# A change to a kernel

A Trainium2 kernel in raw Bass. Each change is traced through the code before it is run; then its result is given, and at the end why.

## The inputs

From the reference program:

~~~python
kernel_name = 'mk_prb_d1_jaxref_r8_3e673c'
~~~

The reference program's inputs, by name, type and shape:

~~~text
L0_attn_x: float32 [8, 512, 128]
L0_attn_ln_g: float32 [128]
L0_attn_ln_b: float32 [128]
L0_attn_combine_w: float32 [128, 256]
L0_attn_combine_b: float32 [128]
L0_attn_f_in_w: float32 [512, 128]
L0_attn_f_conv_w: float32 [256, 4]
L0_attn_f_conv_b: float32 [256]
L0_attn_f_x_w: float32 [40, 256]
L0_attn_f_dt_w: float32 [256, 8]
L0_attn_f_dt_b: float32 [256]
L0_attn_f_A_log: float32 [256, 16]
L0_attn_f_D: float32 [256]
L0_attn_f_out_w: float32 [128, 256]
L0_attn_b_in_w: float32 [512, 128]
L0_attn_b_conv_w: float32 [256, 4]
L0_attn_b_conv_b: float32 [256]
L0_attn_b_x_w: float32 [40, 256]
L0_attn_b_dt_w: float32 [256, 8]
L0_attn_b_dt_b: float32 [256]
L0_attn_b_A_log: float32 [256, 16]
L0_attn_b_D: float32 [256]
L0_attn_b_out_w: float32 [128, 256]
L0_ffn_router_w: float32 [8, 128]
L0_ffn_gate_w: float32 [8, 352, 128]
L0_ffn_up_w: float32 [8, 352, 128]
L0_ffn_down_w: float32 [8, 128, 352]
~~~

## The kernel

This version passes the check below. Parts that the changes do not touch are left out, as marked.

~~~python
import concourse.bass as bass
from concourse import mybir
from contextlib import ExitStack
F32 = mybir.dt.float32
I32 = mybir.dt.int32
U32 = mybir.dt.uint32
ALU = mybir.AluOpType
ACT = mybir.ActivationFunctionType
AX_X = mybir.AxisListType.X
P = 128
NB, L, H = 8, 512, 128
KB = L // P
NBLK = NB * KB
DI, DS, DR, NTAP = 256, 16, 8, 4
NDBC = DR + 2 * DS
G, DD = 4, 32
R = DS // G
J = DI // DD
RH = 2
NSTEP = J * R // RH
UNITS = 2 * NB
E, IF, IFP = 8, 352, 384
NCH = IFP // P
NTILE = NBLK + E - 1
EPS = 1e-5
LAST = UNITS * NSTEP
NP, NR = 3, 5
NA, NH = 4, 13
LEAD = 2
LATE = 2
CLEAR = 3
WARM, WARM_PAUSE = 16, 4
GATHER_ORDER = (0, 1, 2, 3, 6, 4, 5, 7)
NW, ND = 2, 2
SILU_SET, EXP_SET = "silu_and_others", "natural_log_exp_and_others"
GATE_ON_DVE = (3, 4, 5, 2 * UNITS - 1)
C_ON_DVE = (41, 56, 180, 217, 226, LAST - 1)
C_ID, C_TRI, C_SEL, C_IOTA, C_THR, C_NOTFIRST, C_TILE = 0, 128, 256, 288, 296, 328, 584
C_SPREAD = C_TILE + NTILE
C_END = C_SPREAD + 4 * P
NCOL = 14
def front_step(v, even, odd):
    return NSTEP * v + (odd if v % 2 and v > 1 else even)
def fronts(m, even, odd):
    return [v for v in range(1, UNITS) if front_step(v, even, odd) == m]
def turns(m, k):
    return [b for b in range(1, NB) if NSTEP * 2 * b + k == m]
def ln_step(c, part):
    return (0, 3, 6, 9, 13, 15, 18, 21)[c] + (-3, 0, 2, 3, 3, 4, 5)[part]
def norms(m, part):
    return [c for c in range(NB) if ln_step(c, part) == m]
R0 = ln_step(NB - 1, 6) + 1
F0 = R0 + 29
G0 = F0 + 7 * NTILE // 2 + 14
def tiles_at(m, k, more=0):
    return [n for n in range(NTILE + more) if F0 + 7 * n // 2 + k == m]
def gates_at(m, k):
    return [n for n in tiles_at(m, k) if n % 2 or n == NTILE - 1]
def gather_step(b):
    return G0 + 4 * GATHER_ORDER.index(b)
def gathers(m, k):
    return [b for b in range(NB) if gather_step(b) + k == m]
def out_step(b, k):
    s0 = NSTEP * (2 * b + 1)
    if b < NB - 1:
        return s0 + NSTEP + (12, 12, 12, 12, 10, 13, 13, 12)[k]
    return s0 + (8, 9, 17, 21, 4, 22, 25, 17)[k]
STEPS = max(LAST + 6, out_step(NB - 1, 6) + 1, gather_step(NB - 1) + 10)
def place(s):
    return s // 4, s % 2, (s // 2) % 2
def c_on_pool(m):
    return m + 1 - sum(x <= m for x in C_ON_DVE)
def gates_on_dve(i):
    return sum(x <= i for x in GATE_ON_DVE)
def gates_on_pool(i):
    return i + 1 - gates_on_dve(i)
def c_on_dve(m):
    return sum(x <= m for x in C_ON_DVE)
def mamba_moe_kernel(nc, x, in_wT, conv_wT, x_wT, dt_wT, A_log, out_w, comb_wT, comb_b,
                     col_vectors, router_wT, gate_up, down, consts, out):
    ctx = ExitStack()
    with ctx:
        def sb(name, shape, dt=F32):
            return ctx.enter_context(nc.sbuf_tensor(name, shape, dt))
        def sem(name):
            return ctx.enter_context(nc.semaphore(name))
        def sems(name, n):
            return [sem(f"{name}{i}") for i in range(n)]
        def dram(name, shape, dt=F32):
            return nc.dram_tensor(name, shape, dt, kind="Internal").ap()
        xn_d = dram("xn_scratch", (NBLK * P, H))
        attn_d = dram("attn_scratch", (NBLK * P, H))
        sorted_d = dram("sorted_tokens", (NTILE * P, H))
        ffn_d = dram("sorted_ffn", (NTILE * P, H))
        dbc_d = dram("dbc_scratch", (2, NDBC, L))
        def by_batch(t, b):
            return t.rearrange("(b k p) h -> b p k h", b=NB, p=P)[b]
        cst = sb("cst", [P, C_END])
        ones = sb("ones", [P, P])
        w_in = sb("w_in", [P, 2, NTAP + 1, DI])
        w_x = sb("w_x", [P, 2, 2, NDBC])
        w_dt = sb("w_dt", [DR, 2, DI])
# ... lines 103 to 139 left out
        late_in = (xn[:, :, :], attn_in[:, 0, :, :])
        logits = sb("logits", [P, NBLK, E])
        pos_u = sb("pos_u", [P, NBLK], U32)
        ej_i = sb("ej_i", [P, NTILE], I32)
        small = sb("small", [P, 64])
        def bank(name):
            return ctx.enter_context(nc.psum_tensor(name, [P, 512], F32))
        Y, F, M = bank("y"), bank("front"), bank("moe")
        in_b = ctx.enter_context(nc.psum_tensor("in_b", [P, R + 1, L], F32))
        ident = cst[:, C_ID:C_ID + P]
        tri = cst[:, C_TRI:C_TRI + P]
        sel = cst[:, C_SEL:C_SEL + DD]
        def spread(j):
            return cst[:, C_SPREAD + j % 4 * P:C_SPREAD + (j % 4 + 1) * P]
        cwb = C_rep[:, 1, :, :].rearrange("p b c -> p (b c)").rearrange("p (d k c) -> p d k c", d=2, k=NTAP)
        inw_t = B_rep[:, 1, :, :].rearrange("p b c -> p (b c)")[:, 0:2 * 2 * DI].rearrange("p (d c) -> p d c", d=2)
# ... lines 156 to 159 left out
        def conv_bias(d, h):
            return cols[:, 2 * d + h:2 * d + h + 1]
        def dt_bias(d, h):
            return cols[:, 4 + 2 * d + h:5 + 2 * d + h]
        def rows_of(b):
            return gu_w[:, b % 2, :, :].rearrange("p a c -> p (a c)")[:, 0:KB * H].rearrange("p (k h) -> p k h", h=H)
        def scratch(i, n=NBLK * E):
            return gu_w[:, i // 3, :, :].rearrange("p a b -> p (a b)")[:, (i % 3) * 256:(i % 3) * 256 + n]
        in_front, in_back, in_w, in_out, in_all_x = sem("in_front"), sem("in_back"), sem("in_w"), sem("in_out"), sem("in_all_x")
# ... lines 169 to 187 left out
        pe_route, pe_xs, pe_gate, pe_up, pe_down = sem("pe_route"), sem("pe_xs"), sem("pe_gate"), sem("pe_up"), sem("pe_down")
        act_xnT, act_logits, act_xpad = sem("act_xnT"), sem("act_logits"), sem("act_xpad")
        act_rstd, act_xn, act_xn2 = sem("act_rstd"), sem("act_xn"), sem("act_xn2")
        act_xin, act_xi, act_z, act_zs = sem("act_xin"), sem("act_xi"), sem("act_z"), sem("act_zs")
# ... lines 192 to 195 left out
        act_xsT, act_ys = sem("act_xsT"), sem("act_ys")
        act_route, act_fin = sem("act_route"), sem("act_fin")
        act_y, act_up, act_out = sem("act_y"), sem("act_up"), sem("act_out")
        dve_const, dve_win, dve_diag, dve_wout = sem("dve_const"), sem("dve_win"), sem("dve_diag"), sem("dve_wout")
# ... lines 200 to 206 left out
        N_ONE, N_POS, N_TILE_EXPERT = 5, 19, 21
        def wait_delta(e, v, h):
            if v == 0 and h == 0:
                e.wait_ge(dve_delta, 1)
            else:
                e.wait_ge(pool_delta, 2 * v + h)
        def wait_du(e, v, h):
            if v == 0 and h == 0:
                e.wait_ge(dve_du, 1)
            else:
                e.wait_ge(pool_du, 2 * v + h)
        def wait_gated(e, i):
            if i in GATE_ON_DVE:
                e.wait_ge(dve_gated, gates_on_dve(i))
            else:
                e.wait_ge(pool_gated, gates_on_pool(i))
        def wait_bc(e, v):
            if v == 0:
                for h in range(2):
                    e.wait_ge(in_half[h], 16)
            e.wait_ge(in_bc[v % 2], 32 * (v // 2 + 1) - (16 if v % 2 == 0 else 0))
        def du_slot(v, h):
            return 1 + v % 2 if h else 0
        def wait_c(e, m):
            e.wait_ge(pool_C, c_on_pool(m))
            if c_on_dve(m):
                e.wait_ge(dve_C, c_on_dve(m))
        def wait_pair(e, q):
            if q == 0:
                e.wait_ge(act_first, 2)
            else:
                e.wait_ge(in_pair[q % NP], 32 * ((q - 1) // NP + 1 if q % NP else q // NP))
        def sync_program(e):
# ... lines 240 to 243 left out
            e.dma_start(inw_t[:, 0, :], in_wT[:, 0, :]).then_inc(in_front, 16)
            e.dma_start(flat_cwb[:, 0:n], conv_wT[0:n].unsqueeze(0).broadcast_to([P, n])).then_inc(in_front, 16)
            e.dma_start(cols[:, 0:NCOL], col_vectors).then_inc(in_front, 16)
            e.dma_start(w_x[:, :, :, :], x_wT).then_inc(in_w, 16)
            e.dma_start(w_dt[:, :, :], dt_wT).then_inc(in_w, 16)
            e.dma_start(A_sb[:, :, :, :], A_log).then_inc(in_w, 16)
            e.dma_start(x_rest, x[KB * P:, :].rearrange("(n p) h -> p n h", p=P)).then_inc(in_all_x, 16)
            e.dma_start(cst[:, P:], consts[:, P:]).then_inc(in_back, 16)
            e.dma_start(outw_t, out_w).then_inc(in_out, 16)
            e.dma_start(combw_t, comb_wT).then_inc(in_out, 16)
            e.dma_start(rw[:, :], router_wT).then_inc(in_out, 16)
            e.dma_start(comb_bias[:, :], comb_b).then_inc(in_out, 16)
            e.dma_start(inw_t[:, 1, :], in_wT[:, 1, :]).then_inc(in_back, 16)
            e.dma_start(flat_cwb[:, n:], conv_wT[n:].unsqueeze(0).broadcast_to([P, n])).then_inc(in_back, 16)
            def store_norm(c):
                e.wait_ge(act_xn, c + 1)
                e.dma_start(by_batch(xn_d, c), xn[:, :, :]).then_inc(out_xn, 16)
            def load_again(b):
                e.wait_ge(pe_x_turned, b)
                e.dma_start(xn2[:, :, :], by_batch(x, b)).then_inc(in_again, 16)
            def store_dbc(v):
                e.wait_ge(act_dbc, v + 1)
                if v >= 2:
                    wait_bc(e, v - 2)
                e.dma_start(dbc_d[v % 2], dbc).then_inc(out_dbc, 16)
            def load_bc(v):
# ... lines 270 to 273 left out
                if v >= 2:
                    e.wait_ge(dve_mult, NSTEP * (v - 1))
                    wait_c(e, NSTEP * (v - 1) - 1)
                if v == 0:
                    for h in range(2):
# ... lines 279 to 282 left out
                for dst, row in ((B_rep, DR), (C_rep, DR + DS))[0 if v else 1:]:
                    e.dma_start(dst[:, k, :, :].rearrange("p r t -> p (r t)"),
                                dbc_d[k, row:row + DS, :].rearrange("(g r) t -> g (r t)", g=G)
                                .unsqueeze(0).broadcast_to([DD, G, R * L])).then_inc(in_bc[k], 16)
            def load_pair(v, p):
                q = 4 * v + p
                wait_delta(e, v, p // 2)
                for j in range(2):
                    if 2 * q + j >= NR:
                        e.wait_ge(act_decay, 2 * (2 * q + j - NR) + 2)
                    c = (2 * p + j) % 4 * DD
                    e.dma_start(delta_rep[:, (2 * q + j) % NR, :], tmpA[c:c + DD, p // 2, :]
                                .unsqueeze(1).broadcast_to([DD, G, L])).then_inc(in_pair[q % NP], 16)
            store_dbc(0)
            load_bc(0)
# ... lines 298 to 300 left out
            def clear_sorted(n):
                w = min(KB, NTILE - n)
                if n == 0:
                    e.wait_ge(pool_zero, 1)
                e.dma_start(flat[:, n:n + w, :],
                            up_f[:, :, :].rearrange("p a c -> p (a c)")[:, 0:w * H].rearrange(
                                "p (n h) -> p n h", h=H)).then_inc(out_clear, 16)
            for m in range(STEPS):
# ... lines 309 to 344 left out
                for c in range(NB):
                    if R0 + 5 + 20 * c // 8 == m:
                        e.wait_ge(out_xn, 16 * (c + 1))
                        if c >= 2:
# ... lines 349 to 389 left out
        def tensor_program(e):
            def turn_xn(c):
                e.wait_ge(act_xn, c + 1)
                if c == 0:
                    e.wait_ge(act_z, 2)
                else:
                    e.wait_ge(act_logits, c)
                for k in range(KB):
                    i = e.transpose(M[:, k * P:(k + 1) * P], xn[:, k, :], ident)
                i.then_inc(pe_xn_turned, 1)
            def router(c):
                e.wait_ge(act_xnT, c + 1)
                for k in range(KB):
                    i = e.matmul(M[:, k * E:(k + 1) * E], xnT[:, k * P:(k + 1) * P], rw[:, :], start=True, stop=True)
                i.then_inc(pe_logits, 1)
            def turn_x(b):
                e.wait_ge(act_xn2, b + 1)
                if b == 0:
                    e.wait_ge(dve_xn2, 1)
                    e.wait_ge(in_front, 64)
                else:
                    e.wait_ge(act_z, 2 * (2 * b - 1) + 2)
                    if b >= 2:
                        e.wait_ge(act_out, b - 1)
                for k in range(KB):
                    i = e.transpose(F[:, k * P:(k + 1) * P], xn2[:, k, :], ident)
                i.then_inc(pe_x_turned, 1)
            def in_proj(v, h, part):
                b, d = divmod(v, 2)
                if part:
                    pass
                elif h and not v:
                    e.wait_ge(dve_win, 2)
                elif h:
                    e.wait_ge(act_xin, 2 * v - 1)
                elif d == 0 and h == 0:
                    e.wait_ge(act_xpad, b + 1)
                    if v == 0:
                        e.wait_ge(dve_win, 1)
                elif v:
                    if v == 1:
                        e.wait_ge(pool_win, 2)
                    e.wait_ge(act_z, 2 * (v - 1) + 2)
                for k in range(2 * part, 2 * part + 2):
                    at = k if d == 0 else 2 * (NTAP - 1) - k
                    i = e.matmul((M if v == 0 and h else F)[:, :], w_in[:, d, k, h * P:(h + 1) * P], xpad[:, at:at + L],
                                 start=(k == 0), stop=(k == NTAP - 1))
                if part:
                    i.then_inc(pe_in, 1)
            def z_proj(v, h):
                b, d = divmod(v, 2)
                if v == 0:
                    e.wait_ge(dve_win, 3)
                    e.wait_ge(act_first, h + 1)
                elif h:
                    e.wait_ge(act_z, 2 * v + 1)
                else:
                    e.wait_ge(act_dt, 2 * v + 2)
                e.matmul((M if v == 0 and h else F)[:, :], w_in[:, d, NTAP, h * P:(h + 1) * P], xpad[:, 3:3 + L],
                         start=True, stop=True).then_inc(pe_z, 1)
            def x_proj(v):
                d = v % 2
                if v == 0:
                    e.wait_ge(in_w, 48)
                for h in range(2):
                    e.wait_ge(act_xi, 2 * v + h + 1)
                    i = e.matmul(F[0:NDBC, :], w_x[:, d, h, :], xi[:, v % 2, h, :], start=(h == 0), stop=(h == 1))
                i.then_inc(pe_dbc, 1)
            def dt_proj(v, h):
                d = v % 2
                if h and v:
                    e.wait_ge(act_dt, 2 * v + 1)
                else:
                    e.wait_ge(act_dbc, v + 1)
                e.matmul((M if v == 0 and h else F)[:, :], w_dt[:, d, h * P:(h + 1) * P], dbc[0:DR, :], start=True, stop=True).then_inc(pe_dt, 1)
            def spread_du(v, j):
                wait_du(e, v, j // 4)
                if J * v + j >= 2:
                    e.wait_ge(dve_scan, 2 * (J * v + j - 1))
                e.matmul(in_b[:, 2 + 2 * (j % 2), :], spread(j), du[:, du_slot(v, j // 4), :],
                         start=True, stop=True).then_inc(pe_du, 1)
            def first_pair(j):
                e.wait_ge(in_back, 48)
                wait_delta(e, 0, 0)
                e.wait_ge(act_dt, j + 1)
                e.matmul((F, M)[j][:, :], spread(j), tmpA[:, 0, :], start=True, stop=True).then_inc(pe_first, 1)
            def first_skip():
                e.wait_ge(dve_diag, 1)
                e.wait_ge(dve_wout, 1)
                e.matmul(Y[:, :], diag_D[:, 0, :], xi[:, 0, 0, :], start=True, stop=False,
                         skip_group_check=True).then_inc(pe_skip, 1)
            def skip(i):
                u, h = divmod(i, 2)
                if i - 1 in GATE_ON_DVE:
                    wait_gated(e, i - 1)
                else:
                    e.wait_ge(act_y, gates_on_pool(i - 1))
                e.wait_ge(act_xi, i + 1)
                e.wait_ge(dve_diag, 4)
                e.matmul(Y[:, :], diag_D[:, 2 * (u % 2) + h, :], xi[:, u % 2, h, :], start=True, stop=False,
                         skip_group_check=True).then_inc(pe_skip, 1)
            def sum_states(u, h, rh, groups=(0, 1, 2, 3), signal=True):
                m = NSTEP * u + 8 * h
                wait_c(e, m + 2 * groups[-1] + rh)
                for r in range(RH):
                    for c in groups:
                        i = e.matmul(Y[c * DD:(c + 1) * DD, :], sel, hs[:, (m + 2 * c + rh) % NH, r * L:(r + 1) * L],
                                     start=False, stop=(rh == 1 and r == RH - 1), skip_group_check=True)
                if signal:
                    i.then_inc(pe_y, 1)
            def bias_mm(b):
                if b < NB - 1:
                    e.wait_ge(act_z, 2 * (2 * b + 3) + 2)
                else:
                    e.wait_ge(act_out, NB - 1)
                if b == 0:
                    e.wait_ge(dve_const, 1)
                e.matmul(F[:, :].rearrange("p (k h) -> p k h", k=KB), ones[0:1, :],
                         comb_bias[:, :].unsqueeze(1).broadcast_to([1, KB, H]),
                         start=True, stop=False, skip_group_check=True)
            def residual_mm(b):
                e.wait_ge(act_base, b + 1)
                e.matmul(F[:, :], ident, x_in[:, :, :].rearrange("p k h -> p (k h)"),
                         start=False, stop=False, skip_group_check=True).then_inc(pe_base, 1)
            def experts_mm(b):
                e.wait_ge(in_late[b - (NB - LATE)], 64)
                e.matmul(F[:, :], ident, late_in[b - (NB - LATE)].rearrange("p k h -> p (k h)"),
                         start=False, stop=False, skip_group_check=True).then_inc(pe_late, 1)
            def final_mm(b):
                if b:
                    e.wait_ge(act_fin, b)
                else:
                    e.wait_ge(act_ys, NTILE)
                    e.wait_ge(act_up, NTILE)
                e.wait_ge(in_attn[b % 2], 16 * (b // 2 + 1))
                e.matmul(M[:, :], ident, attn_in[:, b % 2, :, :].rearrange("p k h -> p (k h)"), start=True, stop=False)
                e.wait_ge(in_gather[b % 2], 64 * (b // 2 + 1))
                e.matmul(M[:, :], ident, rows_of(b).rearrange("p k h -> p (k h)"),
                         start=False, stop=True).then_inc(pe_fin, 1)
            def out_mm(b, q):
                wait_gated(e, 4 * b + q)
                for k in range(KB):
                    i = e.matmul(F[:, k * H:(k + 1) * H], yg[:, q // 2, q % 2, k * P:(k + 1) * P],
                                 w_out[:, q // 2, q % 2, :], start=False, stop=(q == 3), skip_group_check=True)
                i.then_inc(pe_out, 1)
            e.wait_ge(dve_const, 1)
            for _ in range(WARM):
                e.matmul(F[:, 0:P], ones[:, :], ones[:, :], start=True, stop=True)
            turn_x(0)
            in_proj(0, 0, 0)
            in_proj(0, 0, 1)
            in_proj(0, 1, 0)
            in_proj(0, 1, 1)
            x_proj(0)
            dt_proj(0, 0)
            dt_proj(0, 1)
            e.wait_ge(in_out, 64)
            for d in range(2):
                for h in range(2):
                    i = e.matmul(Y[:, (2 * d + h) * H:(2 * d + h + 1) * H], outw_t[:, d, h * P:(h + 1) * P],
                                 combw_t[:, d, :], start=True, stop=True)
            i.then_inc(pe_wout, 1)
            for _ in range(WARM_PAUSE):
                e.matmul(in_b[:, 0, 0:P], ones[:, :], ones[:, :], start=True, stop=True)
            first_pair(0)
            spread_du(0, 0)
            first_pair(1)
            first_skip()
            for m in range(STEPS):
                u, s = divmod(m, NSTEP)
                for i in range(1, 2 * UNITS):
                    if 8 * i + 8 == m:
                        skip(i)
                if m == 0:
                    z_proj(0, 0)
                    z_proj(0, 1)
                for v in fronts(m, -16, -16):
                    if v > 1:
                        in_proj(v, 0, 0)
                for v in fronts(m, -15, -15):
                    if v == 1:
                        in_proj(v, 0, 0)
                    in_proj(v, 0, 1)
                for v in fronts(m, -14, -14):
                    in_proj(v, 1, 0)
                for v in fronts(m, -13, -13):
                    in_proj(v, 1, 1)
                if m >= 12 and m - 12 < LAST - 8 and (m - 12) % 8 == 0:
                    u2, s2 = divmod(m - 12, NSTEP)
                    sum_states(u2, s2 // 8, 0)
                for v in fronts(m, -10, -11):
                    x_proj(v)
                for b in turns(m, -18):
                    turn_x(b)
                if m % 2 and m + 1 < LAST:
                    v, k = divmod(m + 1, NSTEP)
                    spread_du(v, k // 2)
                for n in tiles_at(m, 8):
                    w = n % NW
                    e.wait_ge(act_xsT, n + 1)
                    if n:
                        e.wait_ge(act_up, n)
                    if n >= 3:
                        e.wait_ge(act_ys, n - 2)
                    e.wait_ge(in_expert[w], 16 * (n // NW + 1))
                    for c in range(NCH):
                        i = e.matmul(M[:, c * P:(c + 1) * P], gu_w[:, w, 0, c * P:(c + 1) * P], xsT[:, n % 2, :],
                                     start=True, stop=True)
                    i.then_inc(pe_gate, 1)
                    if n + 1 < NTILE:
                        e.wait_ge(in_xs[(n + 1) % 2], 16 * ((n + 1) // 2 + 1))
                        e.transpose(M[:, IFP:IFP + P], xs[:, (n + 1) % 2, :], ident).then_inc(pe_xs, 1)
                for c in norms(m, 4):
                    turn_xn(c)
                for n in tiles_at(m, 10, 2):
                    e.wait_ge(act_gate, min(n + 1, NTILE))
                    e.wait_ge(act_xsT, min(n + 2, NTILE))
                    if n >= NTILE:
                        e.wait_ge(act_up, NTILE)
                        e.wait_ge(act_ys, n - 2)
                    if n >= 2:
                        e.wait_ge(pool_acted, n - 1)
                        e.wait_ge(in_down[(n - 2) % ND], 16 * ((n - 2) // ND + 1))
                    for c in range(NCH if n >= 2 else 0):
                        i = e.matmul(M[:, IFP:IFP + H], th_f[:, (n - 2) % 3, c * P:(c + 1) * P],
                                     dn_w[:, (n - 2) % ND, c, :], start=(c == 0), stop=(c == NCH - 1))
                    if n >= 2:
                        i.then_inc(pe_down, 1)
                    for c in range(NCH if n < NTILE else 0):
                        i = e.matmul(M[:, c * P:(c + 1) * P], gu_w[:, n % NW, 1, c * P:(c + 1) * P], xsT[:, n % 2, :],
                                     start=True, stop=True)
                    if n < NTILE:
                        i.then_inc(pe_up, 1)
                for b in gathers(m, 7):
                    if b < NB - LATE:
                        final_mm(b)
                if m >= 13 and m - 13 < LAST - 8 and (m - 13) % 8 == 0:
                    u2, s2 = divmod(m - 13, NSTEP)
                    sum_states(u2, s2 // 8, 1)
                for b in range(NB):
                    if out_step(b, 4) == m:
                        bias_mm(b)
                    if out_step(b, 4) + (1 if b < NB - 1 else 0) == m:
                        residual_mm(b)
                for v in fronts(m, -8, -8):
                    z_proj(v, 0)
                for v in fronts(m, -7, -7):
                    z_proj(v, 1)
                for b in range(NB):
                    if b >= NB - LATE and out_step(b, 7) == m:
                        experts_mm(b)
                    for q in range(4):
                        if out_step(b, q) == m:
                            out_mm(b, q)
                for v in fronts(m, -10, -11):
                    dt_proj(v, 0)
                for v in fronts(m, -9, -10):
                    dt_proj(v, 1)
                for c in norms(m, 5):
                    router(c)
                if m == R0 + 3:
                    e.wait_ge(dve_route, N_ONE)
                    e.matmul(M[:, 0:256], tri, scratch(0), start=True, stop=True)
                    e.matmul(M[:, 256:512], ones[:, :], scratch(0), start=True, stop=True).then_inc(pe_route, 1)
                if m == F0 + 5:
                    e.wait_ge(dve_route, N_TILE_EXPERT)
                    e.wait_ge(in_xs[0], 16)
                    e.transpose(M[:, IFP:IFP + P], xs[:, 0, :], ident).then_inc(pe_xs, 1)
                for rh in range(RH):
                    if m == LAST + 0 + rh:
                        sum_states(UNITS - 1, 1, rh, (0, 1), False)
                for w in range(2):
                    if m == LAST + 2 + 2 * w:
                        for rh in range(RH):
                            sum_states(UNITS - 1, 1, rh, (2 + w,), w)
        def scalar_program(e):
            def inverse_root(first, n):
                e.wait_ge(dve_norm, 4 * min(first, 1) + 4)
                r = rstd[:, first:first + n, :, :].rearrange("p c i k -> p (c i k)")
                e.activation(r, r, ACT.Ln).then_inc(act_rstd, 1)
                e.wait_ge(act_rstd, 2 * min(first, 1) + 1)
                e.activation(r, r, ACT.Exp, scale=-0.5).then_inc(act_rstd, 1)
            def normalize(dst, src, c, i, done, n=KB):
                for k in range(n):
                    o = e.activation(dst[:, k, :], src[:, k, :], ACT.Identity, scale=rstd[:, c, i, k:k + 1],
                                     bias=shift[:, c, i, k:k + 1])
                o.then_inc(done, 1)
            def norm_one(c):
                e.wait_ge(dve_shift, min(c, 1) + 1)
                e.wait_ge(in_x[c % 2], 16 * (c // 2 + 1))
                if c:
                    e.wait_ge(out_xn, 16 * c)
                    e.wait_ge(pe_xn_turned, c)
                normalize(xn, xin[:, c % 2, :, :], c, 0, act_xn)
            def residual(b):
                if b == 0:
                    e.wait_ge(act_rstd, 4)
                    e.wait_ge(dve_shift, 2)
                    e.activation(root1[:, :, :], rstd[:, :, 0, :], ACT.Identity, bias=1.0).then_inc(act_root1, 1)
                    e.wait_ge(act_root1, 1)
                e.wait_ge(in_base, 16 * (b + 1))
                for k in range(KB):
                    o = e.activation(x_in[:, k, :], x_in[:, k, :], ACT.Identity, scale=root1[:, b, k:k + 1],
                                     bias=shift[:, b, 0, k:k + 1])
                o.then_inc(act_base, 1)
            def norm_two(b):
                e.wait_ge(dve_shift, min(b, 1) + 1)
                if b == 0:
                    e.wait_ge(in_x[0], 16)
                else:
                    e.wait_ge(in_again, 16 * b)
                normalize(xn2, xn2 if b else xin[:, 0, :, :], b, 1, act_xn2, KB if b else 2)
            def turned_xn(c):
                e.wait_ge(pe_xn_turned, c + 1)
                e.copy(xnT[:, :], M[:, :]).then_inc(act_xnT, 1)
            def keep_logits(c):
                e.wait_ge(pe_logits, c + 1)
                e.copy(logits[:, c * KB:(c + 1) * KB, :].rearrange("p k e -> p (k e)"),
                       M[:, 0:KB * E]).then_inc(act_logits, 1)
            def turned_x(b):
                e.wait_ge(pe_x_turned, b + 1)
                if b == 0:
                    e.wait_ge(dve_const, 3)
                    e.wait_ge(in_front, 64)
                if b:
                    e.wait_ge(pe_z, 2 * (2 * b - 1) + 2)
                e.activation(xpad[:, 3:3 + L], F[:, :], ACT.Identity,
                             scale=cols[:, 12:13], bias=cols[:, 13:14]).then_inc(act_xpad, 1)
            def first_xi(h):
                e.wait_ge(pe_in, h + 1)
                e.activation(xi[:, 0, h, :], (F, M)[h][:, :], ACT.Silu, bias=conv_bias(0, h)).then_inc(act_xi, 1)
            def keep_xi(v, h):
                e.wait_ge(pe_in, 2 * v + h + 1)
                if v >= 2:
                    e.wait_ge(pe_skip, 2 * (v - 2) + 2)
                    wait_du(e, v - 2, 1)
                e.activation(xi[:, v % 2, h, :], F[:, :], ACT.Identity, bias=conv_bias(v % 2, h)).then_inc(act_xin, 1)
            def keep_z(v, h):
                e.wait_ge(pe_z, 2 * v + h + 1)
                if v >= 2:
                    wait_gated(e, 2 * (v - 2) + h)
                e.copy(zs[:, v % 2, h, :], (M if v == 0 and h else F)[:, :]).then_inc(act_z, 1)
            def silu(v):
                if v < UNITS:
                    e.wait_ge(act_xin, 2 * v)
                    t = xi[:, v % 2, :, :]
                    e.activation(t, t, ACT.Silu).then_inc(act_xi, 2)
                e.wait_ge(act_z, 2 * (v - 1) + 2)
                t = zs[:, (v - 1) % 2, :, :]
                e.activation(t, t, ACT.Silu).then_inc(act_zs, 2)
            def dbc_out(v):
                e.wait_ge(pe_dbc, v + 1)
                if v >= 1:
                    wait_delta(e, v - 1, 1)
                e.copy(dbc, F[0:NDBC, :]).then_inc(act_dbc, 1)
            def dt_out(v, h):
                e.wait_ge(pe_dt, 2 * v + h + 1)
                if h:
                    e.wait_ge(out_dbc, 16 * (v + 1))
                if v >= 1:
                    wait_pair(e, 4 * (v - 1) + 2 * h)
                    wait_pair(e, 4 * (v - 1) + 2 * h + 1)
                t = M if v == 0 and h else F
                if v and h == 0:
                    e.activation(tmpB[:, h, :], t[:, :], ACT.Identity, bias=dt_bias(v % 2, h)).then_inc(act_dt, 1)
                else:
                    e.activation(tmpA[:, h, :], t[:, :], ACT.Relu, bias=dt_bias(v % 2, h))
                    e.activation(tmpB[:, h, :], t[:, :], ACT.Abs, bias=dt_bias(v % 2, h)).then_inc(act_dt, 1)
            def softplus(v, h):
                e.wait_ge(act_dt, 2 * v + h + 1)
                if v and h == 0:
                    e.activation(tmpA[:, h, :], tmpB[:, h, :], ACT.Relu)
                    e.activation(tmpB[:, h, :], tmpB[:, h, :], ACT.Abs).then_inc(act_abs, 1)
                    e.wait_ge(act_abs, v)
                e.activation(tmpB[:, h, :], tmpB[:, h, :], ACT.Exp, scale=-1.0).then_inc(act_exp, 1)
                e.wait_ge(act_exp, 2 * v + h + 1)
                e.activation(tmpB[:, h, :], tmpB[:, h, :], ACT.Ln, bias=1.0).then_inc(act_log, 1)
            def next_y(i):
                u, h = divmod(i, 2)
                e.wait_ge(pe_y, 2 * i + 2)
                if u >= 2:
                    e.wait_ge(pe_out, i - 3)
                e.copy(yg[:, u % 2, h, :], Y[:, :]).then_inc(act_y, 1)
            def decay(m):
                u, s = divmod(m, NSTEP)
                p, rh, jj = place(s)
                q, d = 4 * u + p, u % 2
                if q == 0:
                    e.wait_ge(act_first, jj + 1)
                elif s % 4 == 0:
                    wait_pair(e, q)
                if m == 0:
                    e.wait_ge(act_A, 2)
                    e.wait_ge(dve_const, 4)
                if m >= NA:
                    e.wait_ge(dve_scan, m - NA + 1)
                src = delta_rep[:, (2 * q + jj) % NR, 1:L] if d == 0 else delta_rep[:, (2 * q + jj) % NR, 0:L - 1]
                for r in range(RH):
                    i = e.activation(dA[:, m % NA, r * L + 1:(r + 1) * L], src, ACT.Exp,
                                     scale=A_sb[:, d, 2 * p + jj, RH * rh + r:RH * rh + r + 1])
                i.then_inc(act_decay, 1)
            held = []
            def table(name):
                if held[-1:] != [name]:
                    e.preload_act_table_set(name)
                    held.append(name)
            table(EXP_SET)
            inverse_root(0, 1)
            norm_two(0)
            turned_x(0)
            table(SILU_SET)
            first_xi(0)
            first_xi(1)
            table(EXP_SET)
            dbc_out(0)
            e.wait_ge(in_w, 48)
            e.activation(A_sb[:, :, :, :], A_sb[:, :, :, :], ACT.Exp).then_inc(act_A, 1)
            e.wait_ge(act_A, 1)
            e.mul(A_sb[:, :, :, :], A_sb[:, :, :, :], -1.0).then_inc(act_A, 1)
            dt_out(0, 0)
            softplus(0, 0)
            dt_out(0, 1)
            inverse_root(1, NB - 1)
            for j in range(2):
                e.wait_ge(pe_first, j + 1)
                e.copy(delta_rep[:, j, :], (F, M)[j][:, :]).then_inc(act_first, 1)
                if j == 0:
                    for m in range(2):
                        decay(m)
                    softplus(0, 1)
            for m in range(2, LEAD):
                decay(m)
            for m in range(STEPS):
                if m == 0:
                    keep_z(0, 0)
                    keep_z(0, 1)
                for v in fronts(m, -14, -14):
                    keep_xi(v, 0)
                for v in fronts(m, -10, -11):
                    dbc_out(v)
                for v in fronts(m, -8, -8):
                    dt_out(v, 1)
                for c in norms(m, 6):
                    keep_logits(c)
                if m == R0 - 1:
                    e.wait_ge(act_logits, NB)
                    e.copy(M[:, 0:256], logits[:, :, :].rearrange("p k e -> p (k e)")).then_inc(act_route, 1)
                    e.copy(M[:, 256:512].rearrange("p (k e) -> p k e", e=E),
                           cst[:, C_IOTA:C_IOTA + E].unsqueeze(1).broadcast_to([P, NBLK, E])).then_inc(act_route, 1)
                for v in fronts(m, -7, -7):
                    keep_z(v, 0)
                for v in fronts(m, -9, -9):
                    dt_out(v, 0)
                for n in tiles_at(m, 11, 2):
                    if n < NTILE:
                        e.wait_ge(pe_up, n + 1)
                        if n == 0:
                            e.wait_ge(out_clear, 160)
                        if n >= 2:
                            e.wait_ge(pool_acted, n - 1)
                        e.copy(up_f[:, n % 2, :], M[:, 0:IFP]).then_inc(act_up, 1)
                    if n >= 2:
                        e.wait_ge(pe_down, n - 1)
                        if n >= 4:
                            e.wait_ge(out_ys[n % 2], 16 * ((n - 2) // 2))
                        e.copy(ys[:, n % 2, :], M[:, IFP:IFP + H]).then_inc(act_ys, 1)
                for b in range(NB):
                    if out_step(b, 4) - 1 == m:
                        residual(b)
                for v in fronts(m, -12, -12):
                    keep_xi(v, 1)
                for v in fronts(m, -4, -6):
                    keep_z(v, 1)
                for b in turns(m, -17):
                    turned_x(b)
                for n in tiles_at(m, 9):
                    e.wait_ge(pe_gate, n + 1)
                    e.wait_ge(pe_xs, min(n + 2, NTILE))
                    if n >= 3:
                        e.wait_ge(pe_down, n - 2)
                    if n % 2 or n == NTILE - 1:
                        table(SILU_SET)
                        e.activation(th_f[:, n % 3, :], M[:, 0:IFP], ACT.Silu).then_inc(act_gate, 1)
                    else:
                        e.copy(th_f[:, n % 3, :], M[:, 0:IFP]).then_inc(act_gate, 1)
                    if n + 1 < NTILE:
                        if n >= 1:
                            e.wait_ge(pe_up, n)
                        e.copy(xsT[:, (n + 1) % 2, :], M[:, IFP:IFP + P]).then_inc(act_xsT, 1)
                    if n % 2:
                        e.wait_ge(act_gate, n + 1)
                        t = th_f[:, (n - 1) % 3, :]
                        e.activation(t, t, ACT.Silu).then_inc(act_thf, 2)
                for c in norms(m, 5):
                    turned_xn(c)
                for v in range(1, UNITS + 1):
                    if front_step(v, -12, -12) == m:
                        table(SILU_SET)
                        silu(v)
                if m + LEAD < LAST:
                    table(EXP_SET)
                    decay(m + LEAD)
                for c in norms(m, 1):
                    norm_one(c)
                for b in gathers(m, 7):
                    if b < NB - LATE:
                        e.wait_ge(pe_fin, b + 1)
                        e.copy(attn_in[:, b % 2, :, :].rearrange("p k h -> p (k h)"), M[:, :]).then_inc(act_fin, 1)
                for v in fronts(m, -8, -9):
                    table(EXP_SET)
                    softplus(v, 0)
                if m % 8 == 6 and m >= 8:
                    if m // 8 - 1 not in GATE_ON_DVE:
                        next_y(m // 8 - 1)
                for b in range(NB):
                    if out_step(b, 5) == m:
                        e.wait_ge(pe_out, 4 * b + 4)
                        if b == 0:
                            e.wait_ge(pe_logits, NB)
                        else:
                            e.wait_ge(out_attn, 16 * b)
                        e.copy(xnT[:, :], F[:, :]).then_inc(act_out, 1)
                if m == F0 + 6:
                    e.wait_ge(pe_xs, 1)
                    e.copy(xsT[:, 0, :], M[:, IFP:IFP + P]).then_inc(act_xsT, 1)
                for b in turns(m, -20):
                    norm_two(b)
                for v in fronts(m, -6, -6):
                    table(EXP_SET)
                    softplus(v, 1)
        def vector_program(e):
            def moments_of(first, n, rows, done):
                mom = moments[:, first:first + n, :, :]
                for k in range(n * KB):
                    o = e.bn_stats(stats[:, k, :], rows[:, k, :])
                o.then_inc(dve_norm, 1)
                e.wait_ge(dve_norm, done + 1)
                for k in range(n * KB):
                    o = e.bn_aggr(moments[:, first + k // KB, k % KB, :], stats[:, k, :])
# ... lines 929 to 934 left out
            def shifts(first, n):
                e.wait_ge(act_rstd, 2 * min(first, 1) + 2)
                for i in range(2):
                    o = e.scalar_tensor_tensor(shift[:, first:first + n, i, :], rstd[:, first:first + n, i, :], -1.0,
                                               moments[:, first:first + n, :, 0], ALU.mult, ALU.mult)
                o.then_inc(dve_shift, 1)
            def du_B(m):
                u, s = divmod(m, NSTEP)
                odd = s // 2 % 2
                e.wait_ge(pe_du, J * u + s // 2 + 1)
# ... lines 945 to 954 left out
                else:
                    to, by = in_b[:, 2:4, :][:, ::-1, :], B_rep[:, u % 2, RH:R, :][:, ::-1, :]
                e.tensor_tensor(to, in_b[:, 2 + 2 * odd, :].unsqueeze(1).broadcast_to([P, RH, L]), by,
                                ALU.mult).then_inc(dve_mult, 1)
            def scan(m):
                u, s = divmod(m, NSTEP)
                half, odd = s % 2, s // 2 % 2
                if m >= NH:
# ... lines 963 to 976 left out
            def times_C(m):
                u, s = divmod(m, NSTEP)
                p, rh, jj = place(s)
                e.wait_ge(dve_scan, m + 1)
                e.tensor_tensor(hs[:, m % NH, :], hs[:, m % NH, :],
                                C_rep[:, u % 2, RH * rh:RH * rh + RH, :].rearrange("p r t -> p (r t)"),
                                ALU.mult).then_inc(dve_C, 1)
            def gate(i):
                u, h = divmod(i, 2)
                e.wait_ge(pe_y, 2 * i + 2)
                e.wait_ge(act_zs, i + 1)
                if u >= 2:
                    e.wait_ge(pe_out, 4 * (u // 2) if i == 2 * UNITS - 1 else i - 3)
                e.tensor_tensor(yg[:, u % 2, h, :], Y[:, :], zs[:, u % 2, h, :], ALU.mult).then_inc(dve_gated, 1)
            def route(part):
                one, val, pref, tmp = (scratch(i) for i in range(4))
                rank, cum = M[:, 0:256], M[:, 256:512]
# ... lines 994 to 996 left out
                best, low = small[:, 0:32], small[:, 32:64]
                if part == 0:
                    e.wait_ge(act_logits, NB)
                    e.tensor_reduce(best, logits[:, :, :], AX_X, ALU.max).then_inc(dve_route, 1)
                elif part == 1:
                    e.wait_ge(dve_route, 1)
                    e.wait_ge(act_route, 2)
                    e.tensor_tensor(val.rearrange(ke, e=E), rank.rearrange(ke, e=E),
                                    best.unsqueeze(2).broadcast_to([P, NBLK, E]), ALU.is_ge).then_inc(dve_route, 1)
                elif part == 2:
                    e.wait_ge(dve_route, 2)
                    e.scalar_tensor_tensor(rank.rearrange(ke, e=E), val.rearrange(ke, e=E), -float(E),
                                           M[:, 256:512].rearrange(ke, e=E), ALU.mult, ALU.add).then_inc(dve_route, 1)
                elif part == 3:
                    e.wait_ge(dve_route, 3)
                    e.tensor_reduce(low, rank.rearrange(ke, e=E), AX_X, ALU.min).then_inc(dve_route, 1)
                elif part == 4:
                    e.wait_ge(dve_route, 4)
                    e.tensor_tensor(one.rearrange("p (e k) -> p k e", e=E), rank.rearrange(ke, e=E),
                                    low.unsqueeze(2).broadcast_to([P, NBLK, E]), ALU.is_equal).then_inc(dve_route, 1)
                elif part == 7:
                    e.wait_ge(pe_route, 1)
                    e.tensor_copy(val, M[:, 256:512]).then_inc(dve_route, 1)
                elif part == 8:
                    e.wait_ge(dve_route, 6)
                    e.tensor_tensor_scan(cum, cst[:, C_NOTFIRST:C_NOTFIRST + 256], cum, 0.0,
                                         ALU.mult, ALU.add).then_inc(dve_route, 1)
                    e.tensor_tensor(pref, M[:, 0:256], val, ALU.subtract).then_inc(dve_route, 1)
                elif part == 9:
                    e.wait_ge(dve_route, 8)
                    total = cum.rearrange(ek, e=E)[:, :, NBLK - 1:NBLK].broadcast_to([P, E, NBLK])
                    thr = cst[:, C_THR:C_THR + NBLK].unsqueeze(1).broadcast_to([P, E, NBLK])
                    e.tensor_tensor(tmp.rearrange(ek, e=E), total, thr, ALU.is_gt).then_inc(dve_route, 1)
                elif part == 10:
                    e.wait_ge(dve_route, 9)
                    e.tensor_reduce(ntile, tmp.rearrange(ek, e=E), AX_X, ALU.add).then_inc(dve_route, 1)
                    e.tensor_tensor(pref, pref, cum, ALU.add).then_inc(dve_route, 1)
                elif part == 11:
                    e.wait_ge(dve_route, 11)
                    e.tensor_tensor_scan(end, ones[:, 0:E], ntile, 0.0, ALU.mult, ALU.add).then_inc(dve_route, 1)
                elif part == 12:
                    e.wait_ge(dve_route, 12)
                    e.tensor_tensor(first, end, ntile, ALU.subtract).then_inc(dve_route, 1)
                    e.tensor_copy(end_p, end).then_inc(dve_route, 1)
                elif part == 13:
                    e.wait_ge(dve_route, 14)
                    e.scalar_tensor_tensor(
                        cum.rearrange(ek, e=E), first.unsqueeze(2).broadcast_to([P, E, NBLK]), float(P),
                        pref.rearrange(ek, e=E), ALU.mult, ALU.add).then_inc(dve_route, 1)
                elif part == 14:
                    e.wait_ge(dve_route, 15)
                    e.tensor_tensor(pref, cum, one, ALU.mult).then_inc(dve_route, 1)
                elif part == 15:
                    e.wait_ge(dve_route, 16)
                    e.tensor_reduce(low, pref.rearrange("p (e k) -> p k e", e=E), AX_X, ALU.add).then_inc(dve_route, 1)
                    e.tensor_tensor(
                        te.rearrange("p (n e) -> p n e", e=E), end_p.unsqueeze(1).broadcast_to([P, NTILE, E]),
                        cst[:, C_TILE:C_TILE + NTILE].unsqueeze(2).broadcast_to([P, NTILE, E]),
                        ALU.is_le).then_inc(dve_route, 1)
                elif part == 16:
                    e.wait_ge(dve_route, 18)
                    e.tensor_copy(pos_u[:, :], low).then_inc(dve_route, 1)
                    e.tensor_reduce(tmp[:, 0:NTILE], te.rearrange("p (n e) -> p n e", e=E), AX_X,
                                    ALU.add).then_inc(dve_route, 1)
                elif part == 17:
                    e.wait_ge(dve_route, 20)
                    e.tensor_scalar(ej_i[:, :], tmp[:, 0:NTILE], float(E - 1), None, ALU.min).then_inc(dve_route, 1)
# ... lines 1064 to 1076 left out
            for h in range(2):
                k = slice(h * P, (h + 1) * P)
                e.tensor_tensor(w_in[:, 0, 0:NTAP, k], inw_t[:, 0, k].unsqueeze(1).broadcast_to([P, NTAP, P]),
                                cwb[:, 0, :, k], ALU.mult).then_inc(dve_win, 1)
            e.tensor_copy(w_in[:, 0, NTAP, :], inw_t[:, 0, DI:2 * DI]).then_inc(dve_win, 1)
# ... lines 1082 to 1093 left out
            for m in range(STEPS):
                u, s = divmod(m, NSTEP)
                for i in GATE_ON_DVE:
                    if m == (LAST + 5 if i == 2 * UNITS - 1 else 8 * i + 15):
                        gate(i)
                for i in range(2):
                    if m >= R0:
                        route(2 * (m - R0) + i)
                    if m < LAST and m % 2 == 0:
                        du_B(m + i)
                    elif m < LAST:
                        scan(m - 1 + i)
                for x in C_ON_DVE:
# ... lines 1107 to 1110 left out
            def delta_du(v, h):
                e.wait_ge(act_log, 2 * v + h + 1)
                e.tensor_tensor(tmpA[:, h, :], tmpA[:, h, :], tmpB[:, h, :], ALU.add).then_inc(pool_delta, 1)
                wait_delta(e, v, h)
                e.wait_ge(act_xi, 2 * v + h + 1)
                if v >= 1 + h:
                    e.wait_ge(pe_du, J * (v - 1 - h) + 4 + 4 * h)
                e.tensor_tensor(du[:, du_slot(v, h), :], tmpA[:, h, :], xi[:, v % 2, h, :],
                                ALU.mult).then_inc(pool_du, 1)
# ... lines 1120 to 1190 left out
def shape_constants():
    import numpy as np
    c = np.zeros((P, C_END), np.float32)
    c[:, C_ID:C_ID + P] = np.eye(P)
    c[:, C_TRI:C_TRI + P] = np.triu(np.ones((P, P)), 1)
    c[:, C_SEL:C_SEL + DD] = np.repeat(np.eye(DD), G, axis=0)
    c[:, C_IOTA:C_IOTA + E] = np.arange(E)
    c[:, C_THR:C_THR + NBLK] = P * np.arange(NBLK)
    c[:, C_NOTFIRST:C_NOTFIRST + E * NBLK] = np.tile(np.arange(NBLK) > 0, E)
    c[:, C_TILE:C_TILE + NTILE] = np.arange(NTILE)
    c[:, C_SPREAD:C_SPREAD + 4 * P] = np.repeat(np.eye(P), G, axis=1)
    return c
def kernel(**inputs):
# ... lines 1204 to 1207 left out
    def both(name, lay):
        return np.ascontiguousarray(np.stack([lay(a[f"L0_attn_{d}_{name}"]) for d in "fb"]))
    def halves(v):
        return v.reshape(2, P).T
# ... lines 1212 to 1237 left out
    for name, v in arrays.items():
        v = np.ascontiguousarray(v)
        fed["in_" + name] = v
        args.append(nc.dram_tensor("in_" + name, v.shape, mybir.dt.from_np(v.dtype), kind="ExternalInput").ap())
    out = nc.dram_tensor("out_0", (NBLK * P, H), F32, kind="ExternalOutput").ap()
# ... lines 1243 to 1246 left out
~~~

## The check

Each version is built for the chip and then run in the instruction-level simulator with its race detector on. The run must end, and the outputs must be finite and agree with the reference within bounds. A version can fail by a data race, a semaphore race, a deadlock, NaN or inf, wrong values, a read of memory that it has not written, or a refusal by the build. The simulator fills memory that was never written with NaN and refuses most reads of bytes that still belong to an earlier tile.

## Change 1, to the kernel above

~~~diff
--- before.py
+++ after.py
@@ -46,9 +46,11 @@
 def turns(m, k):
     return [b for b in range(1, NB) if NSTEP * 2 * b + k == m]
 def ln_step(c, part):
-    return (0, 3, 6, 9, 13, 15, 18, 21)[c] + (-3, 0, 2, 3, 3, 4, 5)[part]
+    return (1, 3, 6, 9, 13, 15, 18, 21)[c] + (-3, 0, 2, 3, 3, 4, 5)[part]
 def norms(m, part):
     return [c for c in range(NB) if ln_step(c, part) == m]
+def routers(m):
+    return [c for c in range(NB) if ln_step(c, 5) // 2 * 2 + 1 == m]
 R0 = ln_step(NB - 1, 6) + 1
 F0 = R0 + 29
 G0 = F0 + 7 * NTILE // 2 + 14
@@ -63,7 +65,7 @@
 def out_step(b, k):
     s0 = NSTEP * (2 * b + 1)
     if b < NB - 1:
-        return s0 + NSTEP + (12, 12, 12, 12, 10, 13, 13, 12)[k]
+        return s0 + NSTEP + (11, 11, 12, 12, 10, 13, 13, 12)[k]
     return s0 + (8, 9, 17, 21, 4, 22, 25, 17)[k]
 STEPS = max(LAST + 6, out_step(NB - 1, 6) + 1, gather_step(NB - 1) + 10)
 def place(s):
@@ -554,6 +556,7 @@
             first_pair(0)
             spread_du(0, 0)
             first_pair(1)
+            spread_du(0, 1)
             first_skip()
             for m in range(STEPS):
                 u, s = divmod(m, NSTEP)
@@ -571,9 +574,11 @@
                         in_proj(v, 0, 0)
                     in_proj(v, 0, 1)
                 for v in fronts(m, -14, -14):
-                    in_proj(v, 1, 0)
+                    if v > 1:
+                        in_proj(v, 1, 0)
                 for v in fronts(m, -13, -13):
-                    in_proj(v, 1, 1)
+                    if v > 1:
+                        in_proj(v, 1, 1)
                 if m >= 12 and m - 12 < LAST - 8 and (m - 12) % 8 == 0:
                     u2, s2 = divmod(m - 12, NSTEP)
                     sum_states(u2, s2 // 8, 0)
@@ -581,9 +586,13 @@
                     x_proj(v)
                 for b in turns(m, -18):
                     turn_x(b)
-                if m % 2 and m + 1 < LAST:
+                if m % 2 and m > 1 and m + 1 < LAST:
                     v, k = divmod(m + 1, NSTEP)
                     spread_du(v, k // 2)
+                for v in fronts(m, -13, -13):
+                    if v == 1:
+                        in_proj(v, 1, 0)
+                        in_proj(v, 1, 1)
                 for n in tiles_at(m, 8):
                     w = n % NW
                     e.wait_ge(act_xsT, n + 1)
@@ -643,9 +652,9 @@
                             out_mm(b, q)
                 for v in fronts(m, -10, -11):
                     dt_proj(v, 0)
-                for v in fronts(m, -9, -10):
+                for v in fronts(m, -9, -9):
                     dt_proj(v, 1)
-                for c in norms(m, 5):
+                for c in routers(m):
                     router(c)
                 if m == R0 + 3:
                     e.wait_ge(dve_route, N_ONE)
@@ -820,22 +829,12 @@
             for m in range(2, LEAD):
                 decay(m)
             for m in range(STEPS):
-                if m == 0:
-                    keep_z(0, 0)
-                    keep_z(0, 1)
                 for v in fronts(m, -14, -14):
                     keep_xi(v, 0)
                 for v in fronts(m, -10, -11):
                     dbc_out(v)
                 for v in fronts(m, -8, -8):
                     dt_out(v, 1)
-                for c in norms(m, 6):
-                    keep_logits(c)
-                if m == R0 - 1:
-                    e.wait_ge(act_logits, NB)
-                    e.copy(M[:, 0:256], logits[:, :, :].rearrange("p k e -> p (k e)")).then_inc(act_route, 1)
-                    e.copy(M[:, 256:512].rearrange("p (k e) -> p k e", e=E),
-                           cst[:, C_IOTA:C_IOTA + E].unsqueeze(1).broadcast_to([P, NBLK, E])).then_inc(act_route, 1)
                 for v in fronts(m, -7, -7):
                     keep_z(v, 0)
                 for v in fronts(m, -9, -9):
@@ -889,6 +888,16 @@
                 if m + LEAD < LAST:
                     table(EXP_SET)
                     decay(m + LEAD)
+                if m == 0:
+                    keep_z(0, 0)
+                    keep_z(0, 1)
+                for c in norms(m, 6):
+                    keep_logits(c)
+                if m == R0 - 1:
+                    e.wait_ge(act_logits, NB)
+                    e.copy(M[:, 0:256], logits[:, :, :].rearrange("p k e -> p (k e)")).then_inc(act_route, 1)
+                    e.copy(M[:, 256:512].rearrange("p (k e) -> p k e", e=E),
+                           cst[:, C_IOTA:C_IOTA + E].unsqueeze(1).broadcast_to([P, NBLK, E])).then_inc(act_route, 1)
                 for c in norms(m, 1):
                     norm_one(c)
                 for b in gathers(m, 7):
~~~

### Trace

1. Diff in order.
 - `ln_step(0, ·)` base 0 becomes 1, moving batch 0's norm steps on every queue that uses `norms`.
 - New `routers(m)`, used on the tensor queue.
 - `out_step` k=0,1 goes from 12 to 11 for b<7: `out_mm` into F, `pe_out`.
 - `spread_du(0, 1)` moves ahead of the loop: `in_b` bank 4, `pe_du`; the m=1 call is dropped by `m > 1`.
 - `in_proj(1, 1, ·)` moves behind `spread_du` in step 3: F, `pe_in`.
 - `dt_proj(v, 1)` goes from -10 to -9 for odd v>1: F, `pe_dt`.
 - Scalar queue: `keep_z(0,·)`, `keep_logits` and the two `act_route` copies move behind `decay(m + LEAD)`: F, M, `act_z`, `act_logits`, `act_route`.

2. Constants: NSTEP = 8*4/2 = 16, LAST = 256. The norm bases are 1,3,6,9,13,15,18,21.
 - `norm_one`: those same steps.
 - `turn_xn` (+3): 4,6,9,12,16,18,21,24.
 - `turned_xn` (+4): 5,7,10,13,17,19,22,25.
 - `routers`: 5,7,11,13,17,19,23,25.
 - `keep_logits` (+5): 6,8,11,14,18,20,23,26.
 - R0 = 21+5+1 = 27, set by c=7, so F0, G0 and STEPS keep their values. Each c from 0 to 7 gets one router call, in order, so `pe_logits` counts to 8.

3. Is each router behind its transpose and ahead of the next one? Tensor order is turn 4, router 5, turn 6, router 7, turn 9, router 11, turn 12, router 13, turn 16, router 17, turn 18, router 19, turn 21, router 23, turn 24, router 25. It alternates throughout. `turn_xn(c)` waits `act_logits` c, so M is not overwritten before `keep_logits(c-1)` has read it. `turned_xn(c)` rewrites `xnT` after `pe_xn_turned` c+1, which lies behind router c-1 on a queue whose matmuls, per the Trainium skill's tensor engine page, complete in program order. That closes `xnT`.

4. Can the later `keep_logits` form a cycle? Look where a tensor step needs the same scalar step.
 - c=1, step 6: the tensor queue issues `x_proj(1)` and then waits at `turn_xn(1)` for `act_logits` 1. Scalar step 6 runs `dbc_out(1)` (`pe_dbc` 2, from that `x_proj`), then `decay(8)`, which needs `dve_scan` 5, so scan(4) at vector step 5; that needs `pe_du` 3 from tensor step 3. Then `keep_logits(0)` needs router(0) of step 5. Only after it comes `norm_one(2)`, which waits `pe_xn_turned` 2. The insertion sits above `for c in norms(m, 1)`, so no cycle.
 - c=5, step 18: `keep_xi(2, 0)` needs `pe_in` 5 from step 17; `decay(20)` needs scan(16), whose reused `hs` slot 3 is read by `sum_states` at steps 12 and 13; `keep_logits(4)` needs router(4) at 17. `norm_one(6)` follows. It runs on.
 - Step 23, router(6) and `keep_logits(6)` together: `dt_proj(2,1)` waits `act_dt` 5 from `dt_out(2, 0)`, early in scalar step 23; then router(6) needs `act_xnT` 7 from step 22. `decay(25)` needs scan(21), slot 8, read at tensor step 20. Nothing circular.
 - Step 11: `keep_logits(2)` needs router(2), held by `spread_du(0, 6)`, which needs `dve_scan` 10, vector step 9. Fine.

5. `norm_one(1)` at scalar step 3 waits `pe_xn_turned` 1, now from tensor step 4. Does the tensor queue reach it without scalar steps after that wait? Steps 1 to 4 need `act_z` 2 (scalar step 0), `pool_win` 2, `dve_scan` 2, `act_xin` 1 (scalar step 2) and `act_xn` 1 (scalar step 1). None comes later. Its other wait, `out_xn` 16, comes from `store_norm(0)`; the sync queue's step for it is left out. A preceding `load_pair(0, 3)` would need `act_decay` 6, decay(5), placed in scalar step 3 ahead of `norm_one(1)`. The printed lines show no cycle.
 Likewise `norm_one(5)` at 15 needs `turn_xn(4)` at 16; ahead of it, `skip(1)` wants `next_y(0)` (scalar 14) and `in_proj(2,0,0)` wants `turned_x(1)`, earlier in scalar step 15.

6. `keep_z(0, ·)` after `decay(2)`: that decay needs only `act_first` 2 and has m<4, so no scan wait. `z_proj(0, h)` waits `act_first` h+1, which frees F and M. `in_proj(1,0,0)` and `turn_xn(0)` wait `act_z` 2 before overwriting either bank. Later, not unordered.

7. `spread_du(0, 1)` early: `wait_du` asks `dve_du` 1, as `spread_du(0, 0)` already did. `spread(1)` reads constants covered by `in_back` 48 in `first_pair`. The target is bank `2 + 2 * (1 % 2)` = 4. For index 1 there is no scan wait; did the dropped position supply one? Ahead of it stood `act_z` 2 and `pool_win` 2, neither tied to the printed scans. The tensor writes before it hit F, M, Y and banks 0 and 2. `first_pair(1)` uses M. Part of du_B is left out, so a touch of bank 4 by du_B(0) or (1) cannot be read here; the printed source index puts bank 4 with odd pairs.
 Count: calls are index 0, 1, then m=3 gives `divmod(4,16)`, k//2 = 2, and so on; m=255 is excluded as before. `pe_du` keeps its meaning: value 2 is bank 4.

8. `in_proj(1, 1, ·)`: part 0 waits `act_xin` 1, from `keep_xi(1, 0)` at scalar 2, which waits `pe_in` 3 from tensor step 1. Both parts follow in step 3 with start at k=0 and stop at k=3, giving `pe_in` 4, which `keep_xi(1, 1)` wants at scalar 4. The preceding `spread_du(0, 2)` wants two scans, fed by decays 0 and 1 of the scalar prologue. No write to F falls between. v>1 keeps its places.

9. `dt_proj(v, 1)` for odd v, relative to 32(b+1): `dt_proj(v,0)` at +5, `dt_out(v, 0)` at scalar +7, `dt_proj(v,1)` now tensor +7, `dt_out(v, 1)` scalar +8, `z_proj(v, 0)` tensor +8 with `act_dt` 2v+2. Expert work ahead of it in tensor +7 can wait for `act_up` from scalar +7 at the latest, and that scalar step does not need `pe_dt` 2v+2. Order on F is unchanged.

10. `out_mm(b, 0)` and `(b, 1)` at +11, where `residual_mm` also falls. In the step body the residual loop stands before the `out_mm` loop, so F receives bias with start, residual, q0, q1, then at +12 `experts_mm(6)` for b=6, q2, q3 with stop. Per the Trainium skill's PSUM page, first_mm clears bits, and in this group only the bias matmul, issued first, has it, so the order of the matmuls that accumulate after it does not matter. Gates: i=4b and 4b+1 have sums at 32b+13 and 32b+21; the vector gates 4 and 5 run at steps 47 and 55, while b=1 needs them at 75. The next F write, `turn_x` at +14 for b<6 and `bias_mm(7)` for b=6, waits `act_out`.

11. `act_route` copies at scalar 26: `act_logits` 8 orders them after the last read of M. Vector route part 1 at step 27 waits `act_route` 2, and the `decay(28)` ahead needs scan(24), vector step 25. That holds.

12. Weighing: every printed hazard is ordered by a retained semaphore. The riskiest new access is the early write of bank 4 by `spread_du(0, 1)`, closed by `wait_du` and by the absence of any earlier printed reader; next is the `keep_logits` move, closed by its place before `norm_one`. What remains is the unseen sync schedule for batch 0 and the left-out part of du_B. The forecast is that the version passes.

Verdict before the run: it passes the check (chance of passing: 87 in 100).

### Result

The version passed the check.

## Why change 1 passed

A near version deadlocked:

~~~text
DeadlockException: Deadlock detected!
simulate(): machine quiescent with 46 timeline(s) still parked — deadlock:
  core 0 I-174: parked on SemWait { wait: SyncWait { sync_type: semaphore, id: 179, ant_name: Some("act_decay"), wait_mode: sem_ge_imm, wait_value: Some(30), wait_reg: None }, receive_overhead_ns: 0 }
  core 0 I-2299: parked on SemWait { wait: SyncWait { sync_type: semaphore, id: 200, ant_name: Some("dve_scan"), wait_mode: sem_ge_imm, wait_value: Some(28), wait_reg: None }, receive_overhead_ns: 29 }
[cut]
~~~

From that version to this one:

~~~diff
--- before.py
+++ after.py
@@ -836,9 +836,4 @@
                 for v in fronts(m, -8, -8):
                     dt_out(v, 1)
-                if m == R0 - 1:
-                    e.wait_ge(act_logits, NB)
-                    e.copy(M[:, 0:256], logits[:, :, :].rearrange("p k e -> p (k e)")).then_inc(act_route, 1)
-                    e.copy(M[:, 256:512].rearrange("p (k e) -> p k e", e=E),
-                           cst[:, C_IOTA:C_IOTA + E].unsqueeze(1).broadcast_to([P, NBLK, E])).then_inc(act_route, 1)
                 for v in fronts(m, -7, -7):
                     keep_z(v, 0)
@@ -899,4 +894,9 @@
                 for c in norms(m, 6):
                     keep_logits(c)
+                if m == R0 - 1:
+                    e.wait_ge(act_logits, NB)
+                    e.copy(M[:, 0:256], logits[:, :, :].rearrange("p k e -> p (k e)")).then_inc(act_route, 1)
+                    e.copy(M[:, 256:512].rearrange("p (k e) -> p k e", e=E),
+                           cst[:, C_IOTA:C_IOTA + E].unsqueeze(1).broadcast_to([P, NBLK, E])).then_inc(act_route, 1)
                 for c in norms(m, 1):
                     norm_one(c)
~~~

The easiest break is in scalar step 26. `ln_step(7, 6)` is 21+5 = 26 and `R0 - 1` is also 26, so `keep_logits(7)`, the eighth increment of `act_logits`, shares a step with `e.wait_ge(act_logits, NB)`. The code runs that queue in program order, so the increment must come first. It does: `for c in norms(m, 6):` stands directly before `if m == R0 - 1:`, both behind `decay(m + LEAD)`.

In the near version the wait stayed early while `keep_logits` had moved behind `decay`. The scalar queue then waits at 7 for its own later increment. `decay(28)` is never issued, so `act_decay` stops at 28. The parked wait for 30 is likely `load_pair`: `2 * (2 * q + j - NR) + 2` is 30 at q=9, j=1. At step 27 the vector queue's `route(0)` waits for `act_logits` too, before scan(26), so `dve_scan` stops at 26. The parked wait for 28 is likely `spread_du(1, 7)`, index 15. The part of the message that is shown names semaphores and values, not the scalar wait itself.

The deciding rule comes from the code: a queue cannot wait for an increment it issues later. The original kernel kept both blocks early, in this same order.

On a chip. No chip run of this version is shown, and a pass in the simulator leaves that open.

The trace in hindsight. The forecast was right. One detail of step 4 is false: `hs` slot 3 is read only at tensor step 13, with `rh` 1, because step 12 reads slots 0, 2, 4 and 6; the conclusion there stands. Step 5 speaks of one other wait of `norm_one(1)`, but it also waits for `dve_shift` 2 and `in_x[1]` 16. Step 2's list puts `keep_logits` of batch 7 at 26 and R0 at 27, and step 11 puts the copies at scalar 26 with `act_logits` 8; together they nearly hold the deciding fact. Neither says that the eighth increment is issued on the same queue in the same step, so only block order avoids a deadlock. Step 12 ranked the bank 4 write first and closed the `keep_logits` move by its place before `norm_one`, not by its place before the copies. Step 5 left the sync schedule open and step 7 left du_B open; the pass settles both for the simulator.

To carry over. When a block that increments a semaphore moves later on an in-order queue, find every wait for that semaphore on the same queue and check, at the last trip, that the increment still stands before the wait.
